# A change to a kernel

A Trainium2 kernel in raw Bass for eight cores. Each change is traced through the code before it is run; then its result is given, and at the end why.

## The inputs

The reference program's inputs, by name, type and shape, before any split over the cores:

~~~text
L0_attn_x: float32 [1, 8192, 2048]
L0_attn_Wq: float32 [2048, 2048]
L0_attn_Wk: float32 [512, 2048]
L0_attn_Wv: float32 [512, 2048]
L0_attn_Wo: float32 [2048, 2048]
L0_ffn_W_router: float32 [2048, 8]
L0_ffn_W_gate: float32 [2048, 5504]
L0_ffn_W_up: float32 [2048, 5504]
L0_ffn_W_down: float32 [5504, 2048]
L0_ffn_sA_gate: float32 [2048, 8]
L0_ffn_sB_gate: float32 [8, 5504]
L0_ffn_sA_up: float32 [2048, 8]
L0_ffn_sB_up: float32 [8, 5504]
L0_ffn_sA_down: float32 [5504, 8]
L0_ffn_sB_down: float32 [8, 2048]
L0_ffn_A_gate: float32 [8, 2048, 8]
L0_ffn_B_gate: float32 [8, 8, 5504]
L0_ffn_A_up: float32 [8, 2048, 8]
L0_ffn_B_up: float32 [8, 8, 5504]
L0_ffn_A_down: float32 [8, 5504, 8]
L0_ffn_B_down: float32 [8, 8, 2048]
L0_ffn_expert_bias: float32 [8]
~~~

## The kernel

This version passes the check below. Parts that the changes do not touch are left out, as marked.

~~~python
import numpy as np
import ml_dtypes
from contextlib import ExitStack
import concourse.bass as bass
import concourse.mybir as mybir
from concourse.bass_utils import run_bass_kernel_spmd
F32 = mybir.dt.float32
BF16 = mybir.dt.bfloat16
AF = mybir.ActivationFunctionType
ALU = mybir.AluOpType
AX = mybir.AxisListType
BF = ml_dtypes.bfloat16
D = 2048
NT = 8192
NCORE = 8
TPC = NT // NCORE
NMY = TPC // 128
NALL = NT // 128
NH = 16
NKV = 4
HD = 128
KV = 512
DFF = 5504
NDFF = DFF // 128
NCB = D // 128
# ... lines 26 to 31 left out
C_QBIAS = 2
C_VNEPS = 4
RMS_EPS = float(np.finfo(np.float32).eps)
class Tally:
    def __init__(self):
        self.n = 0
    def up(self):
        self.n += 1
        return 1
# ... lines 41 to 48 stand in the diff
    wu_r = nc.dram_tensor("wu_r", [NDFF, 128, D], F32, kind="ExternalInput").ap()
    wd = nc.dram_tensor("wd", [DFF, D], F32, kind="ExternalInput").ap()
    rup = nc.dram_tensor("rup", [D, 152], F32, kind="ExternalInput").ap()
# ... lines 52 to 55 left out
    ebias = nc.dram_tensor("ebias", [128, 8], F32, kind="ExternalInput").ap()
    eye = nc.dram_tensor("eye", [128, 128], BF16, kind="ExternalInput").ap()
    ones = nc.dram_tensor("ones", [128, 128], BF16, kind="ExternalInput").ap()
# ... lines 59 to 67 stand in the diff
    def sem(name):
        return ctx.enter_context(nc.semaphore(name))
# ... lines 70 to 86 stand in the diff
    ln1 = [at(CONST0 + 1568 + 32 * i, f"ln1_{i}", [128, 8], F32) for i in range(2)]
    ln2 = [at(CONST0 + 1632 + 32 * i, f"ln2_{i}", [128, 8], F32) for i in range(2)]
# ... lines 89 to 108 stand in the diff
    vnT_sb = at(R0 + 53248, "vnT_sb", [128, NKV * TPC], BF16)
    dsum_sb = at(R0 + 61440, "dsum_sb", [32, 512], F32)
    rdn_sb = at(R0 + 63488, "rdn_sb", [128, 512], F32)
# ... lines 112 to 141 left out
    WDQ = [R0 + 24576, R0 + 28672] + [R0 + 4096 * i for i in range(6)] + [L0 + 4096 * i for i in range(5)]
    wdq_sb = [at(a, f"wdq_sb{i}", [128, 4 * 512], BF16) for i, a in enumerate(WDQ)]
    ffn_sb = xn2T
# ... lines 145 to 161 stand in the diff
    yT_ps = ps(bC, "yT_ps", [128, 512], F32)
    dn_ps = ps(bC, "dn_ps", [128, 512], F32)
    bC.close()
# ... lines 165 to 174 left out
    t2_ps = ps(d1P, "t2_ps", [72, TPC], F32)
    d1P.close()
    d2P = ExitStack()
# ... lines 178 to 199 stand in the diff
    y_done, yraw_done = sem("y_done"), sem("yraw_done")
    dsum_done, ydiv_done, yv_done = sem("dsum_done"), sem("ydiv_done"), sem("yv_done")
    dot_done, dot_read, corr_done = sem("dot_done"), sem("dot_read"), sem("corr_done")
# ... lines 203 to 216 left out
    d_var, d_neg, d_rstd, out_done, out_stored = sem("d_var"), sem("d_neg"), sem("d_rstd"), sem("out_done"), sem("out_stored")
    dve_seq = sem("dve_seq")
    act_seq = sem("act_seq")
# ... lines 220 to 225 stand in the diff
    SLOT, SLOT_BEFORE, DOT_SLOT, DOT_BEFORE = {}, {}, {}, {}
    holders = []
    for i in range(NGR + 2):
# ... lines 229 to 231 left out
        if i - 2 in DOT_AT:
            h = DOT_AT[i - 2]
            DOT_SLOT[h], DOT_BEFORE[h] = len(holders) % 3, holders[-3]
            holders.append(("dots", h))
    NCORR = NH + 1
# ... lines 237 to 261 stand in the diff
                s.wait_ge(dn_done, 16 * (h - 1))
            s.dma_start(out=qth[h % 2][:, :], in_=qtd[:, h * TPC:(h + 1) * TPC]).then_inc(qth_in[h % 2], 16)
        s.wait_ge(dn_done, 8 * 24)
        for t in range(2):
            s.dma_start(out=xa2[t][:, :], in_=x_my[t * 128:(t + 1) * 128, :]).then_inc(xr_in[t], 16)
# ... lines 267 to 279 left out
        for q in range(NMY):
            for hf in range(2):
                s.wait_ge(out_done, 2 * q + hf + 1)
                s.dma_start(out=out[q * 128:(q + 1) * 128, hf * 1024:(hf + 1) * 1024],
                            in_=x2r[q % 3][:, hf * 1024:(hf + 1) * 1024]).then_inc(out_stored, 16)
            if q + 3 < NMY:
                s.wait_ge(out_stored, 32 * (q + 1))
# ... lines 287 to 299 stand in the diff
                        in_=rows(woT)[:, cq * 4:(cq + 1) * 4, :]).then_inc(wo_in, 16)
        def gate_up(n):
            g.dma_start(out=cat(wg_sb[n % 4][:, :], NCB), in_=rows(wg_r[n])).then_inc(wgu_in[n % 4], 16)
            g.dma_start(out=cat(wu_sb[n % 4][:, :], NCB), in_=rows(wu_r[n])).then_inc(wgu_in[n % 4], 16)
        def down(n):
# ... lines 305 to 307 left out
            g.dma_start(out=cat(wdq_sb[n % 13][:, 0:nd * 512], nd),
                        in_=rows(wd[f0 * 128:(f0 + nd) * 128, j * 512:(j + 1) * 512])).then_inc(wd_in[n % 13], 16)
# ... lines 310 to 329 left out
        for n in range(13, NQ * NCH):
            g.wait_ge(dch_done, n - 12)
# ... lines 332 to 431 stand in the diff
            v.tensor_tensor(dv_sb[:, lo:hi], dots, vnT, ALU.mult).then_inc(dot_read, 1)
            v.wait_ge(dot_read, k)
            v.tensor_tensor(YT_sb[:, h * TPC + lo: h * TPC + hi], yTs_sb[:, lo:hi], dv_sb[:, lo:hi],
                            ALU.subtract).then_inc(corr_done, 1)
        for u in range(NU):
# ... lines 437 to 447 left out
            for j in range(1, 4):
                v.wait_ge(dve_seq, dv.n)
                add = v.tensor_tensor(dsum_sb[:, :], dn_ps[32 * j:32 * j + 32, :], dsum_sb[:, :], ALU.add)
# ... lines 451 to 539 left out
        for j in range(NQ):
            for q in range(NMY):
# ... lines 542 to 545 left out
                if j == NQ - 1:
# ... lines 547 to 552 left out
                    for hf in range(2):
                        x2 = x2r[q % 3][:, hf * 1024:(hf + 1) * 1024]
                        v.tensor_scalar(x2, x2, 1.0, ln3[b][:, 5:6], ALU.mult, ALU.add).then_inc(dve_seq, dv.up())
                        v.wait_ge(dve_seq, dv.n)
                        v.scalar_tensor_tensor(x2, ffn_sb[:, q * D + hf * 1024: q * D + (hf + 1) * 1024], ln3[b][:, 3:4],
                                               x2, ALU.mult, ALU.add).then_inc(out_done, 1)
    def scalar(a):
        ac = Tally()
        def rstd(dst, src, tmp, scale, eps):
            a.activation(tmp, src, AF.Ln, scale=scale, bias=eps).then_inc(act_seq, ac.up())
            a.wait_ge(act_seq, ac.n)
# ... lines 564 to 615 stand in the diff
                a.wait_ge(dn_done, (G - 8) // 4 + 1)
            a.activation(P_sb[G % 8][:, :], S_ps[SLOT[G]][:, :], AF.Exp).then_inc(e_done, 1)
        def router_exp(t):
# ... lines 619 to 621 left out
            a.activation(r_ex[t % 2][:, :], rps[:, 0:8], AF.Exp, scale=-1.0).then_inc(lex_done, 1)
        def factors_out(t):
            a.wait_ge(tgT_mm, t + 1)
            a.activation(cat(tgu_sb[:, :], 3)[:, :, t * 128:(t + 1) * 128], cat(tgT_ps, 3), AF.Copy).then_inc(tgT_done, 1)
# ... lines 626 to 629 left out
        for t in range(NMY):
# ... lines 631 to 648 left out
            for hf in range(2):
                a.activation(xn2b[:, hf * 1024:(hf + 1) * 1024], xa2[b][:, hf * 1024:(hf + 1) * 1024], AF.Identity,
                             scale=ln2[b][:, 3:4], bias=ln2[b][:, 5:6]).then_inc(xn2_done, 1)
# ... lines 652 to 667 left out
        for j in range(NQ):
            for q in range(NMY):
                a.wait_ge(q_done, j * NMY + q + 1)
                a.activation(ffn_sb[:, q * D + j * 512: q * D + (j + 1) * 512], ops[q][:, :], AF.Copy).then_inc(ffn_done, 1)
                if j == NQ - 1:
# ... lines 673 to 676 left out
                    rstd(ln3[b][:, 3:4], ln3[b][:, 1:2], ln3[b][:, 2:3], 1.0, ln_eps).then_inc(act_seq, ac.up())
                    a.wait_ge(d_neg, q + 1)
                    a.wait_ge(act_seq, ac.n)
# ... lines 680 to 763 stand in the diff
                h, qb = divmod(u, 2)
# ... lines 765 to 770 stand in the diff
                                   qth[h % 2][:, qb * 512:(qb + 1) * 512], start=True, stop=True)
                mm.then_inc(s_done, 1)
            if i >= 2:
                G = i - 2
                u, g = divmod(G, NG)
                kvh = u // (2 * NKV)
# ... lines 777 to 782 stand in the diff
                                   P_sb[G % 8][:, j * 512:(j + 1) * 512], start=(kt == 0), stop=(kt == NALL - 1))
                if g == NG - 1:
                    mm.then_inc(y_done, 1)
                if g % 4 == 3:
                    if g == 3 and u >= 1:
                        te.wait_ge(dsum_done, u)
                    for k in range(8):
                        c = 32 * (k % 4)
                        mm = te.matmul(dn_ps[c:c + 32, :], ones_sb[:, 0:32],
                                       P_sb[(G - 3 + k // 2) % 8][:, (k % 2) * 512:(k % 2 + 1) * 512],
                                       start=(g == 3 and k < 4), stop=(g == NG - 1 and k >= 4), tile_position=(0, c))
                    mm.then_inc(dn_done, 1)
                if G in DOT_AT:
# ... lines 796 to 798 left out
                    for half in range(2 if h < NH - 1 else 1):
                        mm = te.matmul(S_ps[DOT_SLOT[h]][:, half * 512:(half + 1) * 512], ones_sb[:, :],
                                       yv_sb[:, half * 512:(half + 1) * 512], start=True, stop=True)
                    mm.then_inc(dot_done, 1)
        def x2_transposes(t, r):
# ... lines 804 to 808 left out
            for j in range(8):
                c = r * 8 + j
                mm = te.transpose(ctp[:, j * 128:(j + 1) * 128], xn2b[:, c * 128:(c + 1) * 128], eye_sb[:, :])
            mm.then_inc(x2tp_done, 1)
        def router_mm(t):
# ... lines 814 to 817 left out
            for cb in range(NCB):
                mm = te.matmul(rps[:, :], xn2T[:, cb * TPC + t * 128: cb * TPC + (t + 1) * 128],
                               rup_sb[:, cb * 152:(cb + 1) * 152], start=(cb == 0), stop=(cb == NCB - 1))
            mm.then_inc(r_mm, 1)
        def factors_T(t):
# ... lines 823 to 825 left out
            for k in range(3):
                mm = te.transpose(tgT_ps[:, k * 128:(k + 1) * 128], tgu[t % 2][:, k * 72:(k + 1) * 72], eye_sb[:, :])
# ... lines 828 to 830 left out
        for t in range(NMY):
            for oc in range(4):
# ... lines 833 to 841 left out
                for cb in range(NCB):
                    mm = te.matmul(cps[f % 6][:, :], YT_sb[:, cb * TPC + t * 128: cb * TPC + (t + 1) * 128],
# ... lines 844 to 893 left out
        def down_mm(n, q):
            ch = n % NCH
            for dd in range(min(4, NDFF - ch * 4)):
                f = ch * 4 + dd
                mm = te.matmul(ops[q][:, :], hid[:, f * TPC + q * 128: f * TPC + (q + 1) * 128],
# ... lines 899 to 903 left out
        for j in range(NQ - 1):
            for ch in range(NCH):
                n = j * NCH + ch
                te.wait_ge(wd_in[n % 13], 16 * (n // 13 + 1))
                for q in range(NMY):
# ... lines 909 to 914 left out
                    mm = down_mm(n, q)
# ... lines 916 to 932 left out
        block.tensor(tensor)
    return nc
# ... lines 935 to 949 stand in the diff
                         np.asarray(I["L0_ffn_A_up"], f32).transpose(1, 0, 2).reshape(D, 64)], axis=1)
    rup = np.ascontiguousarray(np.concatenate([np.asarray(I["L0_ffn_W_router"], f32), ug, uu], axis=1))
# ... lines 952 to 959 left out
    ebias = np.ascontiguousarray(np.broadcast_to(np.asarray(I["L0_ffn_expert_bias"], f32).reshape(1, 8), (128, 8)))
    consts = np.zeros((128, 8), f32)
    consts[:, C_EPS_LN] = 1e-5
    consts[:, C_EPS_RMS] = RMS_EPS
# ... lines 964 to 970 stand in the diff
    in_maps = []
    for c in range(NCORE):
# ... lines 973 to 982 left out
~~~

## The check

Each version is built for the chip and then run in the instruction-level simulator with its race detector on. The run must end, and the outputs must be finite and agree with the reference within bounds. A version can fail by a data race, a semaphore race, a deadlock, NaN or inf, wrong values, a read of memory that it has not written, or a refusal by the build. The simulator fills memory that was never written with NaN and refuses most reads of bytes that still belong to an earlier tile.

## Change 1, to the kernel above

~~~diff
--- before.py
+++ after.py
@@ -41,8 +41,8 @@
 def build():
     nc = bass.Bass("TRN2", target_bir_lowering=False)
     x_my = nc.dram_tensor("x_my", [NT, D], F32, kind="ExternalInput").ap()
-    wqT = nc.dram_tensor("wqT", [D, D], F32, kind="ExternalInput").ap()
-    wkT = nc.dram_tensor("wkT", [D, KV], F32, kind="ExternalInput").ap()
+    wq_r = nc.dram_tensor("wq_r", [NH, 128, D], F32, kind="ExternalInput").ap()
+    wk_r = nc.dram_tensor("wk_r", [NKV, 128, D], F32, kind="ExternalInput").ap()
     wvT = nc.dram_tensor("wvT", [D, KV], F32, kind="ExternalInput").ap()
     woT = nc.dram_tensor("woT", [D, D], F32, kind="ExternalInput").ap()
     wg_r = nc.dram_tensor("wg_r", [NDFF, 128, D], F32, kind="ExternalInput").ap()
@@ -59,9 +59,7 @@
     consts = nc.dram_tensor("consts", [128, 8], F32, kind="ExternalInput").ap()
     out = nc.dram_tensor("out", [TPC, D], F32, kind="ExternalOutput").ap()
     qtd = nc.dram_tensor("qtd", [128, NH * TPC], BF16, kind="Internal").ap()
-    ktd = nc.dram_tensor("ktd", [128, NKV * TPC], BF16, kind="Internal").ap()
     vnd = nc.dram_tensor("vnd", [128, NKV * TPC], BF16, kind="Internal").ap()
-    vld = nc.dram_tensor("vld", [128, NMY * KV], BF16, kind="Internal").ap()
     ctx = ExitStack()
     def ps(st, name, shape, dt):
         return st.enter_context(nc.psum_tensor(name, shape, dt))
@@ -70,17 +68,15 @@
     def at(off, name, shape, dt):
         return nc.alloc_sbuf_tensor_at(name, shape, dt, offset=off)
     CONST0 = 16512
-    R0 = 18560
+    R0 = CONST0 + 1792
     KV0 = 98272
     UP0 = KV0 + 65536
     TOP0 = UP0 + 32768
     eye_sb = at(CONST0, "eye_sb", [128, 128], BF16)
     ones_sb = at(CONST0 + 288, "ones_sb", [128, 128], BF16)
     consts_sb = at(CONST0 + 1056, "consts_sb", [128, 8], F32)
-    st8 = [at(CONST0 + 1120 + 32 * i, f"st8_{i}", [128, 8], F32) for i in range(2)]
-    rv4 = at(CONST0 + 1184, "rv4", [128, 4], F32)
-    rk4 = [at(CONST0 + 1216 + 32 * i, f"rk4_{i}", [128, 4], F32) for i in range(2)]
-    rq16 = at(CONST0 + 1280, "rq16", [128, 16], F32)
+    lnA = [at(CONST0 + 1120 + 32 * i, f"lnA{i}", [128, 8], F32) for i in range(4)]
+    rv4 = [at(CONST0 + 1248 + 32 * i, f"rv4_{i}", [128, 4], F32) for i in range(2)]
     nshift = at(CONST0 + 1344, "nshift", [128, 8], F32)
     bst1 = at(CONST0 + 1376, "bst1", [128, 24], F32)
     bst2 = at(CONST0 + 1472, "bst2", [128, 24], F32)
@@ -89,20 +85,20 @@
     ln3 = [at(CONST0 + 1696 + 32 * i, f"ln3_{i}", [128, 8], F32) for i in range(2)]
     ebias_sb = at(CONST0 + 1760, "ebias_sb", [128, 8], F32)
     wv_sb = at(R0, "wv_sb", [128, NCB * KV], BF16)
-    wk_sb = at(R0 + 16384, "wk_sb", [128, NCB * KV], BF16)
-    xa = [at(R0 + 32768 + 8192 * i, f"xa{i}", [128, D], F32) for i in range(3)]
-    xn = [at(R0 + 57344 + 4096 * i, f"xn{i}", [128, D], BF16) for i in range(2)]
-    xnT = [at(R0 + 65536 + 4096 * i, f"xnT{i}", [128, D], BF16) for i in range(2)]
-    khat = [at(R0 + 73728 + 1024 * i, f"khat{i}", [128, KV], BF16) for i in range(2)]
-    wq_sb = at(KV0, "wq_sb", [128, NCB * D], BF16)
-    qtstage = at(KV0 + 65536, "qtstage", [128, NH * TPC], BF16)
-    qhat = at(KV0 + 98304, "qhat", [128, D], BF16)
-    ktl_sb = at(KV0 + 102400, "ktl_sb", [128, NKV * TPC], BF16)
-    vl_sb = at(KV0 + 110592, "vl_sb", [128, NMY * KV], BF16)
-    vnTl_sb = at(KV0 + 118784, "vnTl_sb", [128, NKV * TPC], BF16)
-    vnh = [at(KV0 + 126976 + 1024 * i, f"vnh{i}", [128, KV], BF16) for i in range(2)]
+    wk_sb = at(R0 + 16384, "wk_sb", [128, NKV * D], BF16)
+    xa = [at(R0 + 32768 + 8192 * i, f"xa{i}", [128, D], F32) for i in range(2)]
+    xn = [at(R0 + 49152 + 4096 * i, f"xn{i}", [128, D], BF16) for i in range(2)]
+    xnT_sb = at(R0 + 57344, "xnT_sb", [128, NCB * 512], BF16)
+    sq_sb = [at(R0 + 73728 + 1024 * i, f"sq_sb{i}", [128, 512], BF16) for i in range(2)]
+    qst = [at(R0 + 75776 + 1024 * i, f"qst{i}", [128, 512], BF16) for i in range(2)]
+    rr_sb = at(R0 + 77824, "rr_sb", [128, 512], F32)
     KV_sb = at(KV0, "KV_sb", [128, NKV * 2 * NT], BF16)
     KVh = KV_sb[:, :].rearrange("p (h w) -> p h w", h=NKV)
+    KVp = KV_sb[:, :].rearrange("p (k w) -> p k w", k=2 * NKV)
+    xown = lambda cb: KVp[:, cb // 4, 2048 + (cb % 4) * TPC: 2048 + (cb % 4 + 1) * TPC]
+    wqb = lambda h: KVp[:, h, 6144:8192] if h < 4 else KVp[:, 4 + (h - 4) // 3, 2048 * ((h - 4) % 3 + 1):2048 * ((h - 4) % 3 + 2)]
+    vnh = lambda t: KVp[:, t, 1024:1536]
+    vnT_own = KVp[:, :, 1536:2048]
     YT_sb = at(R0, "YT_sb", [128, NH * TPC], BF16)
     qth = [at(R0 + 32768 + 2048 * i, f"qth{i}", [128, TPC], BF16) for i in range(2)]
     P_sb = [at(R0 + 36864 + 2048 * i, f"P_sb{i}", [128, 1024], BF16) for i in range(8)]
@@ -145,17 +141,10 @@
     x2r = [at(a, f"x2r{i}", [128, D], F32) for i, a in enumerate((L0 + 28160, L0 + 36352, GAP0))]
     aC = ExitStack()
     tp_ps = [ps(aC, f"tp_ps{i}", [128, 1024], BF16) for i in range(2)]
-    a0w = ExitStack()
-    qps = ps(a0w, "qps", [128, D], F32)
-    vps = ps(a0w, "vps", [128, KV], F32)
-    kps = ps(a0w, "kps", [128, KV], F32)
-    a0w.close()
-    a1P = ExitStack()
-    kps2 = [ps(a1P, f"kps2_{i}", [128, KV], F32) for i in range(2)]
-    vps2 = [ps(a1P, f"vps2_{i}", [128, KV], F32) for i in range(2)]
-    ktp_ps = ps(a1P, "ktp_ps", [128, KV], BF16)
-    ksq_ps = ps(a1P, "ksq_ps", [128, KV], F32)
-    a1P.close()
+    kq_ps = [ps(aC, f"kq_ps{i}", [128, 512], F32) for i in range(3)]
+    ssq_ps = ps(aC, "ssq_ps", [128, 512], F32)
+    vnT_ps = ssq_ps[:, 0:256].bitcast(BF16)
+    v_ps = [ps(aC, f"v_ps{i}", [128, KV], F32) for i in range(2)]
     aC.close()
     bC = ExitStack()
     S_ps = [ps(bC, f"S_ps{i}", [128, 1024], F32) for i in range(3)]
@@ -178,22 +167,16 @@
     opb = [ps(d2P, f"opb{i}", [128, 512], F32) for i in range(NMY)]
     ops = [opb[i] for i in (6, 7, 2, 3, 0, 1, 4, 5)]
     consts_in = sem("consts_in")
-    x_in = [sem(f"x_in{i}") for i in range(3)]
-    wv_in, wq_in, wk_in = sem("wv_in"), sem("wq_in"), sem("wk_in")
-    ssq_done = sem("ssq_done")
-    var_done = sem("var_done")
-    rstd_done = sem("rstd_done")
-    xn_done = sem("xn_done")
-    xtr_done = sem("xtr_done")
-    xnT_done = sem("xnT_done")
-    qkv_done = sem("qkv_done")
-    qsq_done, qred_done = sem("qsq_done"), sem("qred_done")
-    ksq_done, kred_done = sem("ksq_done"), sem("kred_done")
-    vsq_done, vred_done = sem("vsq_done"), sem("vred_done")
-    krms_done, rms_done = sem("krms_done"), sem("rms_done")
-    hat_done = sem("hat_done")
-    hatT_ps_done, hatT_done = sem("hatT_ps_done"), sem("hatT_done")
-    own_stored, own_back = sem("own_stored"), sem("own_back")
+    x_in = [sem(f"x_in{i}") for i in range(2)]
+    wv_in, wk_in = [sem(f"wv_in{i}") for i in range(4)], sem("wk_in")
+    wq_in = [sem(f"wq_in{i}") for i in range(4)]
+    a_var, a_neg, xn_done = sem("a_var"), sem("a_neg"), sem("xn_done")
+    xtr_done, xnT_done = sem("xtr_done"), sem("xnT_done")
+    v_done, vev_done = sem("v_done"), sem("vev_done")
+    vsq_done, vred_done, rv_done, vnh_done, vnt_done = sem("vsq_done"), sem("vred_done"), sem("rv_done"), sem("vnh_done"), sem("vnt_done")
+    kq_done, sq_done, ssq_done, rr_done, ssq_free = sem("kq_done"), sem("sq_done"), sem("ssq_done"), sem("rr_done"), sem("ssq_free")
+    vn_stored = sem("vn_stored")
+    q_stored = [sem(f"q_stored{i}") for i in range(2)]
     qth_in = [sem("qth_in0"), sem("qth_in1")]
     vn_in = sem("vn_in")
     s_done, e_done, dn_done = sem("s_done"), sem("e_done"), sem("dn_done")
@@ -220,6 +203,21 @@
     SEQ = [(n, nh) for nh in range(2) for n in range(3)] + [(n, nh) for n in range(3, NDFF) for nh in range(2)]
     LAST = {n: max(s for s, k in enumerate(SEQ) if k[0] == n) for n in range(NDFF)}
     NS = len(SEQ)
+    NB = NALL // 4
+    JOBS = [("k", b, j) for b in range(4) for j in range(NKV)] + [("q", hf, h) for h in range(NH) for hf in range(2)] \
+        + [("k", b, j) for b in range(4, NB) for j in range(NKV)]
+    JOB = {k: i for i, k in enumerate(JOBS)}
+    Q0 = JOB["q", 0, 0]
+    USES = []
+    for b in range(NB):
+        if 1 <= b <= 2:
+            USES.append(("vn", 4 * b - 1))
+        if b < 2:
+            USES += [("vn", 4 * b + k) for k in range(3)]
+        USES += [("job", JOB["k", b, j]) for j in range(NKV)]
+        if b == 3:
+            USES += [("job", Q0 + k) for k in range(2 * NH)]
+    FREED = {k: i + 1 for i, k in enumerate(USES)}
     NGR = NU * NG
     DOT_AT = {(2 * h + 2) * NG + 16: h for h in range(NH - 1)}
     DOT_AT[(NU - 1) * NG + 16] = NH - 1
@@ -237,25 +235,26 @@
     cat = lambda ap, c: ap.rearrange("p (c o) -> p c o", c=c)
     rows = lambda ap: ap.rearrange("(c p) o -> p c o", p=128)
     def sync(s):
-        for t in range(NMY + 3):
-            if t >= 3:
-                s.wait_ge(xn_done, t - 2)
-            s.dma_start(out=xa[t % 3][:, :], in_=x_my[t * 128:(t + 1) * 128, :]).then_inc(x_in[t % 3], 16)
-        s.wait_ge(hatT_done, 4 * NMY)
-        s.dma_start(out=qtd[:, :], in_=qtstage[:, :]).then_inc(own_stored, 16)
-        s.dma_start(out=ktd, in_=ktl_sb[:, :]).then_inc(own_stored, 16)
-        s.dma_start(out=vld, in_=vl_sb[:, :]).then_inc(own_stored, 16)
-        s.dma_start(out=vnd, in_=vnTl_sb[:, :]).then_inc(own_stored, 16)
-        s.wait_ge(own_stored, 64)
-        s.dma_start(out=KVh[:, :, 0:TPC], in_=cat(ktd, NKV)).then_inc(own_back, 16)
-        for j in range(NKV):
-            s.dma_start(out=cat(KVh[:, j, NT:NT + TPC], NMY),
-                        in_=cat(vld, NMY)[:, :, j * 128:(j + 1) * 128]).then_inc(own_back, 16)
-        for t in range(NMY + 3, NALL):
-            s.wait_ge(xn_done, t - 2)
-            s.dma_start(out=xa[t % 3][:, :], in_=x_my[t * 128:(t + 1) * 128, :]).then_inc(x_in[t % 3], 16)
-        s.wait_ge(hatT_done, 4 * NMY + (NALL - NMY))
+        for t in range(NALL):
+            if t == 14:
+                s.wait_ge(ssq_free, FREED["vn", NMY - 1])
+                s.dma_start(out=cat(vnd, 2 * NKV), in_=vnT_own).then_inc(vn_stored, 16)
+            if t == 21:
+                for k in range(2 * NH):
+                    h, hf = divmod(k, 2)
+                    s.wait_ge(ssq_free, FREED["job", Q0 + k])
+                    s.dma_start(out=qtd[:, h * TPC + hf * 512: h * TPC + (hf + 1) * 512],
+                                in_=qst[k % 2][:, :]).then_inc(q_stored[k % 2], 16)
+            if t >= 2:
+                s.wait_ge(xn_done, t - 1)
+            s.dma_start(out=xa[t % 2][:, :], in_=x_my[t * 128:(t + 1) * 128, :]).then_inc(x_in[t % 2], 16)
+        for k in range(2):
+            s.wait_ge(q_stored[k], 16 * NH)
+        s.wait_ge(vn_stored, 16)
+        s.wait_ge(xn_done, NALL - 1)
         s.dma_start(out=qth[0][:, :], in_=qtd[:, 0:TPC]).then_inc(qth_in[0], 16)
+        s.wait_ge(v_done, NALL)
+        s.wait_ge(kq_done, len(JOBS))
         s.dma_start(out=vnT_sb[:, :], in_=vnd).then_inc(vn_in, 16)
         for h in range(1, NH):
             if h >= 2:
@@ -287,13 +286,12 @@
                 s.dma_start(out=x2r[q % 3][:, :], in_=out[(q + 3) * 128:(q + 4) * 128, :]).then_inc(x2_in[q % 3], 16)
         s.wait_ge(out_stored, 32 * NMY)
     def gpsimd(g):
-        g.dma_start(out=eye_sb[:, :], in_=eye).then_inc(consts_in, 16)
-        g.dma_start(out=ones_sb[:, :], in_=ones).then_inc(consts_in, 16)
-        g.dma_start(out=ebias_sb[:, :], in_=ebias).then_inc(consts_in, 16)
-        g.dma_start(out=consts_sb[:, :], in_=consts).then_inc(consts_in, 16)
-        g.dma_start(out=cat(wv_sb[:, :], NCB), in_=rows(wvT)).then_inc(wv_in, 16)
-        g.dma_start(out=cat(wq_sb[:, :], NCB), in_=rows(wqT)).then_inc(wq_in, 16)
-        g.dma_start(out=cat(wk_sb[:, :], NCB), in_=rows(wkT)).then_inc(wk_in, 16)
+        for c in range(4):
+            g.dma_start(out=cat(wv_sb[:, c * 4 * KV:(c + 1) * 4 * KV], 4), in_=rows(wvT)[:, 4 * c:4 * c + 4, :]).then_inc(wv_in[c], 16)
+        for j in range(NKV):
+            g.dma_start(out=wk_sb[:, j * D:(j + 1) * D], in_=wk_r[j]).then_inc(wk_in, 16)
+        for h in range(NH):
+            g.dma_start(out=wqb(h), in_=wq_r[h]).then_inc(wq_in[h // 4], 16)
         g.wait_ge(dn_done, 8 * 16)
         for cq in range(4):
             g.dma_start(out=cat(wo_sb[:, cq * 4 * D:(cq + 1) * 4 * D], 4),
@@ -332,100 +330,93 @@
             down(n)
     def vector(v):
         dv = Tally()
-        def moments(src, st, ssq, cnt):
-            v.wait_ge(ssq, cnt)
-            v.wait_ge(dve_seq, dv.n)
-            v.tensor_tensor(st[:, 2:3], st[:, 0:1], st[:, 0:1], ALU.mult).then_inc(dve_seq, dv.up())
-            v.wait_ge(dve_seq, dv.n)
-            return v.scalar_tensor_tensor(st[:, 2:3], st[:, 2:3], -1.0 / D, st[:, 1:2], ALU.mult, ALU.add)
-        def neg_mean_rstd(st):
-            v.tensor_tensor(st[:, 5:6], st[:, 0:1], st[:, 3:4], ALU.mult).then_inc(dve_seq, dv.up())
-            v.wait_ge(dve_seq, dv.n)
-            v.tensor_scalar(st[:, 5:6], st[:, 5:6], -1.0 / D, None, ALU.mult).then_inc(dve_seq, dv.up())
-            v.wait_ge(dve_seq, dv.n)
-        def a_sum(t):
-            v.wait_ge(x_in[t % 3], 16 * (t // 3 + 1))
-            v.tensor_reduce(st8[t % 2][:, 0:1], xa[t % 3][:, :], AX.X, ALU.add).then_inc(dve_seq, dv.up())
-            moments(xa[t % 3], st8[t % 2], ssq_done, t + 1).then_inc(var_done, 1)
-        def a_norm(t):
-            st = st8[t % 2]
-            v.wait_ge(rstd_done, t + 1)
-            if t >= 2:
-                v.wait_ge(xtr_done, 2 * (t - 1))
-            neg_mean_rstd(st)
-            v.tensor_scalar(xn[t % 2][:, :], xa[t % 3][:, :], st[:, 3:4], st[:, 5:6],
-                            ALU.mult, ALU.add).then_inc(xn_done, 1)
-        def a_xT(t, r):
-            v.wait_ge(xtr_done, 2 * t + r + 1)
-            if t >= 2:
-                v.wait_ge(qkv_done, t - 1)
-            v.tensor_copy(xnT[t % 2][:, r * 1024:(r + 1) * 1024], tp_ps[r][:, :]).then_inc(xnT_done, 1)
+        def x_stats(t):
+            if t >= NALL:
+                return
+            st = lnA[t % 4]
+            v.wait_ge(x_in[t % 2], 16 * (t // 2 + 1))
+            for k in range(4):
+                v.bn_stats(bst1[:, 6 * k:6 * k + 6], xa[t % 2][:, k * 512:(k + 1) * 512]).then_inc(dve_seq, dv.up())
+            v.wait_ge(dve_seq, dv.n)
+            v.bn_aggr(st[:, 0:2], bst1[:, :]).then_inc(a_var, 1)
+            v.wait_ge(a_var, t + 1)
+            v.tensor_scalar(st[:, 4:5], st[:, 0:1], -1.0, None, ALU.mult).then_inc(a_neg, 1)
+        def xT_out(t):
+            if t >= NALL:
+                return
+            b, k = divmod(t, 4)
+            for r in range(2):
+                v.wait_ge(xtr_done, 2 * t + r + 1)
+                if t < NMY:
+                    v.tensor_copy(KVp[:, 2 * r:2 * r + 2, 2048:6144].rearrange("p k (c q) -> p k c q", c=4)[:, :, :, t * 128:(t + 1) * 128],
+                                  tp_ps[r][:, :].rearrange("p (k c q) -> p k c q", k=2, c=4)).then_inc(xnT_done, 1)
+                    continue
+                if t >= NMY + 4:
+                    v.wait_ge(v_done, t - 3)
+                    v.wait_ge(kq_done, JOB["k", b - 1, NKV - 1] + 1)
+                v.tensor_copy(cat(xnT_sb[:, :], NCB)[:, 8 * r:8 * r + 8, k * 128:(k + 1) * 128],
+                              cat(tp_ps[r][:, :], 8)).then_inc(xnT_done, 1)
+        def scale(i):
+            kind, b, j = JOBS[i]
+            v.wait_ge(rr_done, i + 1)
+            if kind == "k":
+                if b == 3:
+                    v.wait_ge(vn_stored, 16)
+                dst = KVh[:, j, b * 512:(b + 1) * 512]
+            else:
+                k = i - Q0
+                if k >= 2:
+                    v.wait_ge(q_stored[k % 2], 16 * (k // 2))
+                dst = qst[k % 2][:, :]
+            v.tensor_tensor(dst, kq_ps[i % 3][:, :], rr_sb[:, :], ALU.mult).then_inc(ssq_free, 1)
+        def vn_scale(t):
+            v.wait_ge(vsq_done, t + 1)
+            v.tensor_reduce(rv4[t % 2][:, :], cat(qst[t % 2][:, :], NKV), AX.X, ALU.add).then_inc(vred_done, 1)
+            v.wait_ge(rv_done, t + 1)
+            r = rv4[t % 2][:, :].rearrange("p (h o) -> p h o", o=1).broadcast_to([128, NKV, 128])
+            v.tensor_tensor(cat(vnh(t), NKV), cat(v_ps[t % 2][:, :], NKV), r, ALU.mult).then_inc(vnh_done, 1)
+        def vnT_out(t):
+            v.wait_ge(vnt_done, t + 1)
+            dst = KVp[:, :, 1536:2048].rearrange("p (j b) q -> p j b q", b=2)[:, :, t // 4, (t % 4) * 128:(t % 4 + 1) * 128]
+            v.tensor_copy(dst, cat(vnT_ps, NKV)).then_inc(ssq_free, 1)
         v.wait_ge(consts_in, 64)
-        for t in range(NMY):
-            b = t % 2
-            a_sum(t)
-            a_norm(t)
-            for r in range(2):
-                a_xT(t, r)
-            v.wait_ge(qsq_done, t + 1)
-            v.tensor_reduce(rq16[:, :], qhat[:, :].rearrange("p (h d) -> p h d", h=16), AX.X, ALU.add).then_inc(qred_done, 1)
-            v.wait_ge(ksq_done, t + 1)
-            v.tensor_reduce(rk4[b][:, :], khat[b][:, :].rearrange("p (h d) -> p h d", h=4), AX.X, ALU.add).then_inc(kred_done, 1)
-            v.wait_ge(vsq_done, t + 1)
-            v.tensor_reduce(rv4[:, :], vl_sb[:, t * KV:(t + 1) * KV].rearrange("p (h d) -> p h d", h=4),
-                            AX.X, ALU.add).then_inc(vred_done, 1)
-            v.wait_ge(rms_done, t + 1)
-            for h in range(NH):
-                v.tensor_scalar(qhat[:, h * 128:(h + 1) * 128], qps[:, h * 128:(h + 1) * 128],
-                                rq16[:, h:h + 1], None, ALU.mult)
-            for j in range(NKV):
-                v.tensor_scalar(khat[b][:, j * 128:(j + 1) * 128], kps[:, j * 128:(j + 1) * 128],
-                                rk4[b][:, j:j + 1], None, ALU.mult)
-                v.tensor_scalar(vnh[b][:, j * 128:(j + 1) * 128],
-                                vps[:, j * 128:(j + 1) * 128], rv4[:, j:j + 1], None, ALU.mult)
-            v.tensor_copy(vl_sb[:, t * KV:(t + 1) * KV], vps[:, :]).then_inc(hat_done, 1)
-            for r in range(2):
-                v.wait_ge(hatT_ps_done, 4 * t + r + 1)
-                v.tensor_copy(qtstage[:, :].rearrange("p (h q) -> p h q", h=NH)[:, r * 8:(r + 1) * 8, t * 128:(t + 1) * 128],
-                              tp_ps[r][:, :].rearrange("p (j q) -> p j q", j=8)).then_inc(hatT_done, 1)
-            for r, dst in ((0, ktl_sb), (1, vnTl_sb)):
-                v.wait_ge(hatT_ps_done, 4 * t + 3 + r)
-                v.tensor_copy(cat(dst[:, :], NKV)[:, :, t * 128:(t + 1) * 128],
-                              cat(tp_ps[r][:, 0:KV], NKV)).then_inc(hatT_done, 1)
-        for i in range(NMY - 2, NALL + 3):
-            t = i + 2
-            if NMY <= t < NALL:
-                a_sum(t)
-            t = i + 1
-            if NMY <= t < NALL:
-                a_norm(t)
-            t = i
-            if NMY <= t < NALL:
-                for r in range(2):
-                    v.wait_ge(xtr_done, 2 * t + 2)
-                    v.wait_ge(qkv_done, t - 1)
-                    v.tensor_copy(xnT[t % 2][:, r * 1024:(r + 1) * 1024], tp_ps[r][:, :]).then_inc(xnT_done, 1)
-            t = i - 2
-            if NMY <= t < NALL:
-                b = t % 2
-                v.wait_ge(krms_done, t + 1)
-                if t >= NMY + 2:
-                    v.wait_ge(hatT_ps_done, 4 * NMY + t - 1 - NMY)
-                for j in range(NKV):
-                    v.tensor_scalar(khat[b][:, j * 128:(j + 1) * 128], kps2[b][:, j * 128:(j + 1) * 128],
-                                    rk4[b][:, j:j + 1], None, ALU.mult)
-                if t < NMY + 2:
-                    v.wait_ge(own_back, 80)
-                v.tensor_copy(KVh[:, :, NT + t * 128:NT + (t + 1) * 128], cat(vps2[b][:, :], NKV)).then_inc(hat_done, 1)
-            t = i - 3
-            if NMY <= t < NALL:
-                v.wait_ge(hatT_ps_done, 4 * NMY + t + 1 - NMY)
-                v.tensor_copy(KVh[:, :, t * 128:(t + 1) * 128], cat(ktp_ps[:, :], NKV)).then_inc(hatT_done, 1)
-            t = i - 1
-            if NMY <= t < NALL:
-                v.wait_ge(ksq_done, t + 1)
-                v.tensor_reduce(rk4[t % 2][:, :], ksq_ps[:, :].rearrange("p (h d) -> p h d", h=4),
-                                AX.X, ALU.add).then_inc(kred_done, 1)
+        x_stats(0)
+        x_stats(1)
+        xT_out(0)
+        x_stats(2)
+        x_stats(3)
+        for b in range(NB):
+            t = 4 * b
+            xT_out(t + 1)
+            if b >= 1:
+                scale(JOB["k", b, 0] - 1)
+            if 1 <= b <= 2:
+                vn_scale(t - 1)
+            x_stats(t + 4)
+            xT_out(t + 2)
+            if b < 2:
+                vn_scale(t)
+            if 1 <= b <= 2:
+                vnT_out(t - 1)
+            xT_out(t + 3)
+            x_stats(t + 5)
+            if b < 2:
+                vn_scale(t + 1)
+                vnT_out(t)
+                vn_scale(t + 2)
+                vnT_out(t + 1)
+            x_stats(t + 6)
+            if b < 2:
+                vnT_out(t + 2)
+            scale(JOB["k", b, 0])
+            x_stats(t + 7)
+            scale(JOB["k", b, 1])
+            xT_out(t + 4)
+            scale(JOB["k", b, 2])
+            if b == 3:
+                for k in range(2 * NH):
+                    scale(Q0 + k - 1)
+        scale(len(JOBS) - 1)
         def correct(h, dots, lo, hi, k):
             vnT = vnT_sb[:, (h // NKV) * TPC + lo: (h // NKV) * TPC + hi]
             v.wait_ge(dot_done, k)
@@ -564,52 +555,86 @@
             return a.activation(dst, tmp, AF.Exp, scale=-0.5)
         ln_eps = consts_sb[:, C_EPS_LN:C_EPS_LN + 1]
         rms_eps = consts_sb[:, C_EPS_RMS:C_EPS_RMS + 1]
-        def a_ssq(t):
-            a.wait_ge(x_in[t % 3], 16 * (t // 3 + 1))
+        def x_norm(t):
+            if t >= NALL:
+                return
+            st = lnA[t % 4]
+            a.wait_ge(a_var, t + 1)
+            rstd(st[:, 3:4], st[:, 1:2], st[:, 2:3], 1.0, ln_eps).then_inc(act_seq, ac.up())
+            a.wait_ge(a_neg, t + 1)
+            a.wait_ge(act_seq, ac.n)
+            a.activation(st[:, 5:6], st[:, 4:5], AF.Copy, scale=st[:, 3:4]).then_inc(act_seq, ac.up())
+            a.wait_ge(act_seq, ac.n)
             if t >= 2:
                 a.wait_ge(xtr_done, 2 * (t - 1))
-            a.activation(xn[t % 2][:, :], xa[t % 3][:, :], AF.Square, accum_out=st8[t % 2][:, 1:2]).then_inc(ssq_done, 1)
-        def a_rstd(t):
-            st = st8[t % 2]
-            a.wait_ge(var_done, t + 1)
-            rstd(st[:, 3:4], st[:, 2:3], st[:, 4:5], 1.0 / D, ln_eps).then_inc(rstd_done, 1)
+            a.activation(xn[t % 2][:, :], xa[t % 2][:, :], AF.Identity, scale=st[:, 3:4], bias=st[:, 5:6]).then_inc(xn_done, 1)
+        def v_out(t):
+            a.wait_ge(v_done, t + 1)
+            if t < NMY:
+                a.activation(qst[t % 2][:, :], v_ps[t % 2][:, :], AF.Square).then_inc(vsq_done, 1)
+            elif t < NMY + 4:
+                a.wait_ge(vnt_done, NMY)
+            elif t < NMY + 8:
+                a.wait_ge(vn_stored, 16)
+            a.activation(KVh[:, :, NT + t * 128:NT + (t + 1) * 128], cat(v_ps[t % 2][:, :], NKV), AF.Copy).then_inc(vev_done, 1)
+        def v_norm(t):
+            a.wait_ge(vred_done, t + 1)
+            rstd(rv4[t % 2][:, :], rv4[t % 2][:, :], rv4[t % 2][:, :], 1.0, consts_sb[:, C_VNEPS:C_VNEPS + 1]).then_inc(rv_done, 1)
+        def square(i):
+            a.wait_ge(kq_done, i + 1)
+            if i >= 2:
+                a.wait_ge(ssq_done, i - 1)
+            a.activation(sq_sb[i % 2][:, :], kq_ps[i % 3][:, :], AF.Square).then_inc(sq_done, 1)
+        def root(i):
+            a.wait_ge(ssq_done, i + 1)
+            a.activation(ssq_ps[:, :], ssq_ps[:, :], AF.Ln, scale=1.0 / HD, bias=rms_eps).then_inc(act_seq, ac.up())
+            a.wait_ge(act_seq, ac.n)
+            if JOBS[i][0] == "q":
+                a.activation(rr_sb[:, :], ssq_ps[:, :], AF.Exp, scale=-0.5, bias=consts_sb[:, C_QBIAS:C_QBIAS + 1]).then_inc(rr_done, 1)
+            else:
+                a.activation(rr_sb[:, :], ssq_ps[:, :], AF.Exp, scale=-0.5).then_inc(rr_done, 1)
+        a.dma_start(out=consts_sb[:, :], in_=consts).then_inc(consts_in, 16)
+        a.dma_start(out=eye_sb[:, :], in_=eye).then_inc(consts_in, 16)
+        a.dma_start(out=ones_sb[:, :], in_=ones).then_inc(consts_in, 16)
+        a.dma_start(out=ebias_sb[:, :], in_=ebias).then_inc(consts_in, 16)
         a.wait_ge(consts_in, 64)
-        for t in range(NMY):
-            b = t % 2
-            a_ssq(t)
-            a_rstd(t)
-            a.wait_ge(qkv_done, t + 1)
-            if t >= 1:
-                a.wait_ge(hatT_ps_done, 4 * t - 2)
-            a.activation(qhat[:, :], qps[:, :], AF.Square).then_inc(qsq_done, 1)
-            a.wait_ge(qred_done, t + 1)
-            a.activation(rq16[:, :], rq16[:, :], AF.Ln, scale=1.0 / HD, bias=rms_eps).then_inc(act_seq, ac.up())
-            a.wait_ge(act_seq, ac.n)
-            a.activation(rq16[:, :], rq16[:, :], AF.Exp, scale=-0.5, bias=consts_sb[:, C_QBIAS:C_QBIAS + 1])
-            if t >= 2:
-                a.wait_ge(hatT_ps_done, 4 * (t - 1))
-            a.activation(khat[b][:, :], kps[:, :], AF.Square).then_inc(ksq_done, 1)
-            a.wait_ge(kred_done, t + 1)
-            rstd(rk4[b][:, :], rk4[b][:, :], rk4[b][:, :], 1.0 / HD, rms_eps).then_inc(krms_done, 1)
-            a.activation(vl_sb[:, t * KV:(t + 1) * KV], vps[:, :], AF.Square).then_inc(vsq_done, 1)
-            a.wait_ge(vred_done, t + 1)
-            rstd(rv4[:, :], rv4[:, :], rv4[:, :], 1.0, consts_sb[:, C_VNEPS:C_VNEPS + 1]).then_inc(rms_done, 1)
-        for i in range(NMY - 2, NALL + 3):
-            t = i - 2
-            if NMY <= t < NALL:
-                a.wait_ge(kred_done, t + 1)
-                rstd(rk4[t % 2][:, :], rk4[t % 2][:, :], rk4[t % 2][:, :], 1.0 / HD, rms_eps).then_inc(krms_done, 1)
-            t = i + 2
-            if NMY <= t < NALL:
-                a_ssq(t)
-            t = i + 1
-            if NMY <= t < NALL:
-                a_rstd(t)
-            t = i - 1
-            if NMY <= t < NALL:
-                a.wait_ge(qkv_done, t + 1)
-                a.wait_ge(kred_done, t)
-                a.activation(ksq_ps[:, :], kps2[t % 2][:, :], AF.Square).then_inc(ksq_done, 1)
+        x_norm(0)
+        x_norm(1)
+        x_norm(2)
+        for b in range(NB):
+            t = 4 * b
+            x_norm(t + 3)
+            if 1 <= b <= 2:
+                v_norm(t - 1)
+            v_out(t)
+            if b == 4:
+                root(JOB["k", b, 0] - 1)
+            x_norm(t + 4)
+            if b < 2:
+                v_norm(t)
+            v_out(t + 1)
+            x_norm(t + 5)
+            if b < 2:
+                v_norm(t + 1)
+            v_out(t + 2)
+            i = JOB["k", b, 0]
+            square(i)
+            if b < 2:
+                v_norm(t + 2)
+            square(i + 1)
+            root(i)
+            x_norm(t + 6)
+            square(i + 2)
+            root(i + 1)
+            square(i + 3)
+            root(i + 2)
+            v_out(t + 3)
+            root(i + 3)
+            if b == 3:
+                square(Q0)
+                for k in range(1, 2 * NH):
+                    square(Q0 + k)
+                    root(Q0 + k - 1)
         for G in range(NU * NG):
             a.wait_ge(s_done, G + 1)
             if G >= 8:
@@ -680,84 +705,101 @@
                     a.activation(ln3[b][:, 5:6], ln3[b][:, 4:5], AF.Identity, scale=ln3[b][:, 3:4],
                                  bias=nshift[:, q:q + 1]).then_inc(d_rstd, 1)
     def tensor(te):
-        te.wait_ge(consts_in, 64)
-        for t in range(NMY):
-            b = t % 2
+        def x_transposes(t):
+            if t >= NALL:
+                return
             te.wait_ge(xn_done, t + 1)
-            if t >= 1:
-                te.wait_ge(hatT_done, 4 * t)
             for r in range(2):
+                if t >= 1:
+                    te.wait_ge(xnT_done, 2 * (t - 1) + r + 1)
                 for j in range(8):
                     c = r * 8 + j
-                    mm = te.transpose(tp_ps[r][:, j * 128:(j + 1) * 128], xn[b][:, c * 128:(c + 1) * 128], eye_sb[:, :])
+                    mm = te.transpose(tp_ps[r][:, j * 128:(j + 1) * 128], xn[t % 2][:, c * 128:(c + 1) * 128], eye_sb[:, :])
                 mm.then_inc(xtr_done, 1)
-            te.wait_ge(xnT_done, 2 * t + 2)
-            if t == 0:
-                te.wait_ge(wq_in, 16)
-                te.wait_ge(wv_in, 16)
-                te.wait_ge(wk_in, 16)
-            else:
-                te.wait_ge(hat_done, t)
+        def v_mm(t):
+            if t >= 2:
+                te.wait_ge(vev_done, t - 1)
+            if 2 <= t < NMY + 2:
+                te.wait_ge(vnh_done, t - 1)
             for cb in range(NCB):
-                lhs = xnT[b][:, cb * 128:(cb + 1) * 128]
-                for oc in range(4):
-                    te.matmul(qps[:, oc * 512:(oc + 1) * 512], lhs, wq_sb[:, cb * D + oc * 512: cb * D + (oc + 1) * 512],
-                              start=(cb == 0), stop=(cb == NCB - 1))
-                te.matmul(vps[:, :], lhs, wv_sb[:, cb * KV:(cb + 1) * KV], start=(cb == 0), stop=(cb == NCB - 1))
-                mm = te.matmul(kps[:, :], lhs, wk_sb[:, cb * KV:(cb + 1) * KV], start=(cb == 0), stop=(cb == NCB - 1))
-            mm.then_inc(qkv_done, 1)
-            te.wait_ge(hat_done, t + 1)
-            for r in range(2):
-                for j in range(8):
-                    h = r * 8 + j
-                    mm = te.transpose(tp_ps[r][:, j * 128:(j + 1) * 128], qhat[:, h * 128:(h + 1) * 128], eye_sb[:, :])
-                mm.then_inc(hatT_ps_done, 1)
-            te.wait_ge(hatT_done, 4 * t + 1)
+                if cb % 8 == 0:
+                    te.wait_ge(xnT_done, 2 * t + cb // 8 + 1)
+                if t == 0 and cb % 4 == 0:
+                    te.wait_ge(wv_in[cb // 4], 16)
+                if t < NMY:
+                    lhs = xown(cb)[:, t * 128:(t + 1) * 128]
+                else:
+                    lhs = xnT_sb[:, cb * 512 + (t % 4) * 128: cb * 512 + (t % 4 + 1) * 128]
+                mm = te.matmul(v_ps[t % 2][:, :], lhs, wv_sb[:, cb * KV:(cb + 1) * KV], start=(cb == 0), stop=(cb == NCB - 1))
+            mm.then_inc(v_done, 1)
+        def vn_transposes(t):
+            te.wait_ge(vnh_done, t + 1)
+            if FREED["vn", t] >= 2:
+                te.wait_ge(ssq_free, FREED["vn", t] - 1)
             for j in range(NKV):
-                mm = te.transpose(tp_ps[0][:, j * 128:(j + 1) * 128], khat[b][:, j * 128:(j + 1) * 128], eye_sb[:, :])
-            mm.then_inc(hatT_ps_done, 1)
-            te.wait_ge(hatT_done, 4 * t + 2)
-            for j in range(NKV):
-                mm = te.transpose(tp_ps[1][:, j * 128:(j + 1) * 128], vnh[b][:, j * 128:(j + 1) * 128], eye_sb[:, :])
-            mm.then_inc(hatT_ps_done, 1)
-        for i in range(NMY - 2, NALL + 3):
-            t = i
-            if NMY <= t < NALL:
-                te.wait_ge(xn_done, t + 1)
-                te.wait_ge(xnT_done, 2 * t)
-                if t == NMY:
-                    te.wait_ge(hatT_done, 4 * NMY)
-                for r in range(2):
-                    for j in range(8):
-                        c = r * 8 + j
-                        mm = te.transpose(tp_ps[r][:, j * 128:(j + 1) * 128], xn[t % 2][:, c * 128:(c + 1) * 128], eye_sb[:, :])
-                    mm.then_inc(xtr_done, 1)
-            t = i - 3
-            if NMY <= t < NALL:
-                te.wait_ge(hat_done, t + 1)
-                if t > NMY:
-                    te.wait_ge(hatT_done, 4 * NMY + t - NMY)
-                for j in range(NKV):
-                    mm = te.transpose(ktp_ps[:, j * 128:(j + 1) * 128], khat[t % 2][:, j * 128:(j + 1) * 128], eye_sb[:, :])
-                mm.then_inc(hatT_ps_done, 1)
-            t = i - 1
-            if NMY <= t < NALL:
-                te.wait_ge(xnT_done, 2 * t + 2)
-                if t >= NMY + 2:
-                    te.wait_ge(ksq_done, t - 1)
-                    te.wait_ge(hat_done, t - 1)
-                for cb in range(NCB):
-                    lhs = xnT[t % 2][:, cb * 128:(cb + 1) * 128]
-                    te.matmul(kps2[t % 2][:, :], lhs, wk_sb[:, cb * KV:(cb + 1) * KV], start=(cb == 0), stop=(cb == NCB - 1))
-                    mm = te.matmul(vps2[t % 2][:, :], lhs, wv_sb[:, cb * KV:(cb + 1) * KV],
-                                   start=(cb == 0), stop=(cb == NCB - 1))
-                mm.then_inc(qkv_done, 1)
+                mm = te.transpose(vnT_ps[:, j * 128:(j + 1) * 128], vnh(t)[:, j * 128:(j + 1) * 128], eye_sb[:, :])
+            mm.then_inc(vnt_done, 1)
+        def job(i):
+            kind, b, j = JOBS[i]
+            if i >= 3:
+                te.wait_ge(ssq_free, FREED["job", i - 3])
+            if i == 0:
+                te.wait_ge(wk_in, 64)
+            if kind == "q" and b == 0 and j % 4 == 0:
+                te.wait_ge(wq_in[j // 4], 64)
+            if kind == "k":
+                te.wait_ge(xnT_done, 8 * (b + 1))
+            for cb in range(NCB):
+                if kind == "q":
+                    w, x = wqb(j)[:, cb * 128:(cb + 1) * 128], xown(cb)[:, b * 512:(b + 1) * 512]
+                else:
+                    w = wk_sb[:, j * D + cb * 128: j * D + (cb + 1) * 128]
+                    x = xown(cb)[:, b * 512:(b + 1) * 512] if b < 2 else xnT_sb[:, cb * 512:(cb + 1) * 512]
+                mm = te.matmul(kq_ps[i % 3][:, :], w, x, start=(cb == 0), stop=(cb == NCB - 1))
+            mm.then_inc(kq_done, 1)
+        def squares_sum(i):
+            te.wait_ge(sq_done, i + 1)
+            if FREED["job", i] >= 2:
+                te.wait_ge(ssq_free, FREED["job", i] - 1)
+            te.matmul(ssq_ps[:, :], ones_sb[:, :], sq_sb[i % 2][:, :], start=True, stop=True).then_inc(ssq_done, 1)
+        te.wait_ge(consts_in, 64)
+        x_transposes(0)
+        for b in range(NB):
+            t = 4 * b
+            i = JOB["k", b, 0]
+            x_transposes(t + 1)
+            v_mm(t)
+            if b == 4:
+                squares_sum(i - 1)
+            if 1 <= b <= 2:
+                vn_transposes(t - 1)
+            x_transposes(t + 2)
+            v_mm(t + 1)
+            if b < 2:
+                vn_transposes(t)
+            x_transposes(t + 3)
+            v_mm(t + 2)
+            if b < 2:
+                vn_transposes(t + 1)
+            job(i)
+            if b < 2:
+                vn_transposes(t + 2)
+            x_transposes(t + 4)
+            for k in range(1, NKV):
+                job(i + k)
+                squares_sum(i + k - 1)
+            v_mm(t + 3)
+            squares_sum(i + NKV - 1)
+            if b == 3:
+                job(Q0)
+                for k in range(1, 2 * NH):
+                    job(Q0 + k)
+                    squares_sum(Q0 + k - 1)
         def buffer_free(holder):
             if holder is not None and holder[0] == "scores":
                 te.wait_ge(e_done, holder[1] + 1)
             elif holder is not None:
                 te.wait_ge(dot_read, holder[1] + 1)
-        te.wait_ge(hatT_done, 4 * NMY + NALL - NMY)
         for i in range(NGR + 2):
             if i < NGR:
                 u, g = divmod(i, NG)
@@ -765,6 +807,10 @@
                 if qb == 0 and g == 0:
                     te.wait_ge(qth_in[h % 2], 16 * (h // 2 + 1))
                 buffer_free(SLOT_BEFORE[i])
+                if i == 0:
+                    te.wait_ge(xnT_done, 2 * NALL)
+                if 1 <= i <= 2:
+                    te.wait_ge(ssq_free, len(USES) - 2 + i)
                 for j in range(2):
                     kt = 2 * g + j
                     mm = te.matmul(S_ps[SLOT[i]][:, j * 512:(j + 1) * 512], KVh[:, h // NKV, kt * 128:(kt + 1) * 128],
@@ -777,6 +823,8 @@
                 te.wait_ge(e_done, G + 1)
                 if g == 0 and u >= 1:
                     te.wait_ge(yraw_done, u)
+                if G == 0:
+                    te.wait_ge(vev_done, NALL)
                 for j in range(2):
                     kt = 2 * g + j
                     mm = te.matmul(yT_ps[:, :], KVh[:, kvh, NT + kt * 128:NT + (kt + 1) * 128],
@@ -935,15 +983,16 @@
 def prep_inputs(I):
     f32 = np.float32
     x = np.ascontiguousarray(np.asarray(I["L0_attn_x"], dtype=f32).reshape(NT, D))
-    wqT = np.ascontiguousarray(np.asarray(I["L0_attn_Wq"], f32).T)
-    wkT = np.ascontiguousarray(np.asarray(I["L0_attn_Wk"], f32).T)
+    blocks = lambda w, n: np.ascontiguousarray(w.reshape(NCB, 128, n, 128).transpose(2, 1, 0, 3).reshape(n, 128, D))
+    wq_r = blocks(np.asarray(I["L0_attn_Wq"], f32).T, NH)
+    wk_r = blocks(np.asarray(I["L0_attn_Wk"], f32).T, NKV)
     wvT = np.ascontiguousarray(np.asarray(I["L0_attn_Wv"], f32).T)
     woT = np.ascontiguousarray(np.asarray(I["L0_attn_Wo"], f32).T)
     wg = np.asarray(I["L0_ffn_W_gate"], f32)
     wu = np.asarray(I["L0_ffn_W_up"], f32)
     wd = np.ascontiguousarray(np.asarray(I["L0_ffn_W_down"], f32))
-    wg_r = np.ascontiguousarray(wg.reshape(NCB, 128, NDFF, 128).transpose(2, 1, 0, 3).reshape(NDFF, 128, D))
-    wu_r = np.ascontiguousarray(wu.reshape(NCB, 128, NDFF, 128).transpose(2, 1, 0, 3).reshape(NDFF, 128, D))
+    wg_r = blocks(wg, NDFF)
+    wu_r = blocks(wu, NDFF)
     ug = np.concatenate([np.asarray(I["L0_ffn_sA_gate"], f32),
                          np.asarray(I["L0_ffn_A_gate"], f32).transpose(1, 0, 2).reshape(D, 64)], axis=1)
     uu = np.concatenate([np.asarray(I["L0_ffn_sA_up"], f32),
@@ -964,7 +1013,7 @@
     consts[:, C_QBIAS] = -0.5 * np.log(128.0)
     consts[:, C_VNEPS] = 1e-24
     common = dict(
-        wqT=wqT, wkT=wkT, wvT=wvT, woT=woT, wg_r=wg_r, wu_r=wu_r, wd=wd,
+        wq_r=wq_r, wk_r=wk_r, wvT=wvT, woT=woT, wg_r=wg_r, wu_r=wu_r, wd=wd,
         rup=rup, vbg=vbg, vbu=vbu, udn=udn, vbd=vbd, ebias=ebias,
         eye=np.eye(128, dtype=BF), ones=np.ones((128, 128), BF), consts=consts,
     )
~~~

### Trace

1. Hunks in order.
   - DRAM: `wq_r`, `wk_r` replace `wqT`, `wkT`; `ktd`, `vld` go.
   - SBUF: `R0` becomes `CONST0 + 1792`; new `lnA`, `rv4` pair, `xnT_sb`, `sq_sb`, `qst`, `rr_sb`, and views `xown`, `wqb`, `vnh`, `vnT_own` inside `KV_sb`.
   - PSUM: `tp_ps`×2, `kq_ps`×3, `ssq_ps` (aliased by `vnT_ps`), `v_ps`×2.
   - Semaphores renamed; tables `JOBS`, `USES`, `FREED`.
   - sync, gpsimd, vector, scalar and tensor phase A rewritten; three waits added at attention start; host layout through `blocks`.

2. Space. `lnA` runs CONST0+1120 to 1248, `rv4` from 1248 to 1296, `nshift` at 1344: clear. `ebias_sb` ends at 1792, so R0 = 18304. Above R0: `wv_sb` 0–16384, `wk_sb` to 32768, `xa` to 49152, `xn` to 57344, `xnT_sb` to 73728, `sq_sb` to 75776, `qst` to 77824, `rr_sb` to 79872. The end is 98176, below KV0 = 98272. PSUM uses 2+3+1+2 = 8 banks of 2 KiB.

3. KV views. `KVp` has 8 blocks of 8192 elements; block 2j is K of head j and 2j+1 is its V. `xown` takes blocks 0–3, columns 2048–6144; `wqb(0..3)` takes 6144–8192 there; `wqb(4..15)` takes blocks 4–7, columns 2048–8192. `vnh(t)` is block t, columns 1024–1536; `vnT_own` is columns 1536–2048 everywhere. None overlap, nor touch own K/V columns 0–1024.

4. Does the final K/V overwrite these too early? V tiles 8–11 land on `vnh`: `a.wait_ge(vnt_done, NMY)` covers all its readers. V tiles 12–15 land on `vnT_own`: `vn_stored` 16. For K, block b=2 scales follow `vnT_out(7)`, whose wait is `vnt_done` 8, on the same queue; b=3 has `v.wait_ge(vn_stored, 16)`. Tile 16 of V hits `xown` and `wqb` columns: ACT first ran `square(Q0 + 31)`, which waits for `kq_done` Q0+32, so every q matmul is complete. K at b=4 follows `scale(Q0+31)`. All are closed.

5. `ssq_ps` order. `USES` begins vn0, vn1, vn2, jobs 0–3, vn3, vn4–6, jobs 4–7, vn7. DVE increments: `vnT_out(0..2)`, `scale(0..2)`, then at b=1 `scale(3)`, `vnT_out(3)`; the same order. PE matches: `squares_sum(3)` ends b=0 and `vn_transposes(3)` follows `v_mm(4)`. Each PE write waits for the preceding use's release. At the q end, DVE covers Q0−1 to Q0+30 in b=3; Q0+31 comes in b=4 on all three engines.

6. Is single `rr_sb` overwritten early? `root(i)` waits `ssq_done` i+1, and `squares_sum(i)` waited for the previous release, which includes `scale(i-1)`. The chain protects it. `sq_sb[i%2]` is protected by `a.wait_ge(ssq_done, i - 1)`. `kq_ps[i%3]` is reused after `FREED["job", i - 3]`. ACT and DVE never meet on a bank: `scale(i)` follows `rr_done` i+1, after ACT's reads of that bank.

7. `v_ps`. `vn_scale(t)` reads after `rv_done`, which ACT raises after `v_out(t)`'s copy on its strict FIFO. Tile t+2 waits for `vev_done` t+1 and, for own tiles, `vnh_done` t+1. `qst` as square scratch: `v_norm(t)` waits `vred_done` before `v_out(t+2)`. As q staging, job k waits `q_stored[k%2]` at 16·(k//2), exactly the store of k−2.

8. Could first trips hang? Trip b=0: DVE does stats 0 and 1, `xT_out(0)`, stats 2 and 3. Load 2 needs `xn_done` 1, load 3 needs 2; neither norm needs a transpose. `x_norm(4)` needs `xtr_done` 6, tile 2, issued after `v_mm(0)`. `vn_scale(2)` needs `v_norm(2)`, behind `square(0)`, hence `job(0)`, behind `vn_transposes(1)`, which needs release 1. DVE issued `vnT_out(0)` before `vn_scale(2)`, so no cycle. `job(3)` needs `scale(0)`; that needs `job(1)` and `squares_sum(0)`. Fine.

9. Single `xnT_sb`. `xT_out(t+4)` sits after `scale(i+1)` and waits `kq_done` for job i+3; `job(i+3)` needs only `scale(i)`. It also waits for `v_done` 4b+1. Later tiles need `v_mm` of their own column only; tile 4b+7 needs `v_mm(4b+3)`, at the end of PE's trip b. Reads are protected and the order progresses.

10. The sync detours. At t=14 it waits for vn7's release; `vnT_out(7)` precedes `x_stats(14)` on DVE, so nothing depends on load 14. At t=21 it drains 32 q stores. Getting there needs `xn_done` 19, and `x_norm(18)` is before the q jobs. `scale(Q0+31)` follows `xT_out(17)`, while ACT needs only `x_norm(19)` and `v_out(16)`; inputs up to 20 are loaded. It progresses.

11. Statistics. `lnA[t%4]` is rewritten by `x_stats(t+4)` after load t+4, which waited `xn_done` t+3. `bst1` is reused after `a_var`. `xn[t%2]` waits `xtr_done` 2(t−1), completion of tile t−2. `rv4[t%2]` is reused after `vsq_done`, behind `v_mm(t)` and `vnh_done`.

12. Layout and legality. `blocks` gives [n][p][cb][128]; the matmul's lhsT slice yields head dimension on partitions and tokens on columns, and the ones matmul broadcasts the sum of squares. `xT_out` maps chunk r·8+k·4+c to block 2r+k, matching `xown`. `vnT_out` writes block 2j+t//4, and `cat(vnd, 8)` places it at j·1024+(t//4)·512. DVE products take one PSUM input each. As the Trainium skill's PSUM page requires, engine writes into PSUM are 4-byte; `vnT_ps` gets 2-byte transposes with even unit-step runs. Gpsimd issues the casting loads.

13. DMA counts: `consts_in`, `wk_in`, each `wq_in` reach 64 over four DMAs and are waited in full. The Trainium skill's DMA page says intermediate counts prove nothing; each `x_in` slot has one load in flight.

14. Handover. S buffer 0 covers the `tp_ps` banks: `xnT_done` 128. The 96 jobs end at 95, on `kq_ps[2]`. S buffer 1 covers `kq_ps[0]`, `kq_ps[1]`, last jobs 93 and 94: the i=1 wait is all but the last release. Buffer 2 covers `kq_ps[2]` and `ssq_ps`: all releases. The slot assignment itself is partly left out. `yT_ps` and V reads have `vev_done` 64. `qth` lies inside `xa[0]`, last used by tile 62: `xn_done` 63 suffices. `vnT_sb` covers `xn[1]` and part of `xnT_sb`: `v_done` 64 and `kq_done` 96. `q_stored` 256 per slot guards `qtd`.

15. Unprinted lines hold later buffers above R0+65536; their first writes are not visible. `AF.Copy` with a per-partition scale in `x_norm` is an ACTIVATE scale operand, which the ScalarE page allows.

16. No failure follows from the printed lines. The riskiest access is `v_out(16)` overwriting `xown` and `wqb` columns, closed by `a.wait_ge(kq_done, i + 1)` in `square(Q0 + 31)`. The forecast is a pass; residual risk lies in the left-out later phase.

Verdict before the run: it passes the check (chance of passing: 84 in 100).

### Result

The version passed the check. It also gave the right result on a Trainium2 chip.

## Why change 1 passed

A near version deadlocked:

~~~text
DeadlockException: Deadlock detected!
simulate(): machine quiescent with 5 timeline(s) still parked — deadlock:
  Core 0: DVE waits for ACT, ACT waits for DVE.
  Core 0: DVE is stuck at I-773 (EventSemaphore, just before kernel.py:377): rv_done (Sem121) is 1 and must be >= 2. ACT I-3582 (Activation, kernel.py:556) would add 1, but comes 13 instructions after I-3569, where ACT is stuck; 6 more instructions would add to it.
  Core 0: ACT is stuck at I-3569 (EventSemaphore, just before kernel.py:554): a_var (Sem112) is 5 and must be >= 6. DVE I-783 (BNStatsAggregate, kernel.py:341) would add 1, but comes 10 instructions after I-773, where DVE is stuck; 58 more instructions would add to it.
[cut]
~~~

From that version to this one:

~~~diff
--- before.py
+++ after.py
@@ -400,9 +400,8 @@
                 vnT_out(t - 1)
             xT_out(t + 3)
+            x_stats(t + 5)
             if b < 2:
                 vn_scale(t + 1)
                 vnT_out(t)
-            x_stats(t + 5)
-            if b < 2:
                 vn_scale(t + 2)
                 vnT_out(t + 1)
~~~

It could most easily have broken in the first trip, in the order of statistics and v-norm work on DVE against ACT. On ACT, `x_norm(t + 5)` stands before `v_norm(t + 1)`. On DVE, `vn_scale(t + 1)` waits for `rv_done` t+2, a count that is reached only with the increment of `v_norm(t + 1)`. So `x_stats(t + 5)`, which raises the `a_var` that `x_norm(t + 5)` needs, must come before `vn_scale(t + 1)` on DVE. The line `x_stats(t + 5)` directly after `xT_out(t + 3)` does this.

The near version has it after `vnT_out(t)`. At b=0, DVE I-773 waits for `rv_done` 2, that is `vn_scale(1)`. ACT I-3569 waits for `a_var` 6, that is `x_norm(5)`. The increment to 6 comes from DVE I-783, behind I-773, and the increment to 2 from ACT I-3582, behind I-3569. Each queue is in order, so neither moves.

In this version `x_stats(5)` can run: load 5 needs `xn_done` 4, and `x_norm(3)` comes early. `x_norm(5)` also needs `xtr_done` 8, tile 3, whose transposes follow `vn_transposes(0)`; that needs only `vn_scale(0)`, already issued. The rule comes from the code's two program orders and the message.

The trace in hindsight. The forecast was right. Step 8 carried the hang question, and none of its statements is false on recount. It tested `vn_scale(2)` against `v_norm(2)` and `job(0)`, but never `vn_scale(1)` against `v_norm(1)`, which stands behind `x_norm(5)` and so behind `x_stats(5)`. That is the pair on which the near version hangs, so "no cycle" was reached without it. Step 16 named `v_out(16)` as the riskiest access; that guard is sound, but the near run failed elsewhere. Steps 14 and 15 rested partly on left-out lines, the slot assignment and the later buffers; the pass on simulator and chip shows no failure from them in those runs.

To carry over. When two in-order engines are software-pipelined by hand with semaphores in both directions, list each one's program order for the first trip and check every wait: the producer must not stand behind a wait whose own increment comes later on the waiting engine.
